# A change to a kernel

A Trainium2 kernel in raw Bass. Each change is traced through the code before it is run; then its result is given, and at the end why.

## The inputs

From the reference program:

~~~python
kernel_name = 'mk_prb_d1_jaxref_r4_85c1eb'
~~~

The reference program's inputs, by name, type and shape:

~~~text
L0_attn_x: float32 [4, 512, 512]
L0_attn_w_in: float32 [512, 2320]
L0_attn_conv_w: float32 [1280, 4]
L0_attn_conv_b: float32 [1280]
L0_attn_dt_bias: float32 [16]
L0_attn_A_log: float32 [16]
L0_attn_D: float32 [16]
L0_attn_norm_w: float32 [1024]
L0_attn_w_out: float32 [1024, 512]
L0_ffn_W1: float32 [2048, 512]
L0_ffn_W2: float32 [512, 2048]
L0_ffn_W3: float32 [2048, 512]
~~~

## The kernel

This version passes the check below. Parts that the changes do not touch are left out, as marked.

~~~python
import numpy as np
import concourse.bass as bass
from concourse import mybir
from contextlib import ExitStack
FP32, FP16, BF16, I32 = mybir.dt.float32, mybir.dt.float16, mybir.dt.bfloat16, mybir.dt.int32
ALU, ACT, AX = mybir.AluOpType, mybir.ActivationFunctionType, mybir.AxisListType
P = 128
NB, L, D = 4, 512, 512
KD = D // P
E, NH, HD, NS = 1024, 16, 64, 128
QE = E // P
CONV = E + 2 * NS
MC, MZ = CONV // P, E // P
TAPS = 4
NC = L // P
HF = 2048
JF = HF // P
EPS = 1e-5
HID = 2.0 ** -23
XS = 1024.0
NT = MC + MZ + 2 * JF
PARTS, W2R = 5, 4
AHEAD = 3
FREE_BANK = 3
DT = 2 * E + 2 * NS
B_TILE, C_TILE = QE, QE + 1
CONV_ORDER = [B_TILE, C_TILE] + list(range(QE))
G0 = 4
N_FRONT = MC + MZ
G1_PIECES = ((4, 8), (8, 12), (12, 16), (16, 18))
QUADS = 2 * JF // 4
QUADS_EARLY = 3
G1_ACT, G1_DVE = 3, 3
WARM = (32, 8)
FIRST = ("B G1S C C0 G1N C1 Z0 DT C2 DTL Z1 C3 Z2 SUM C4 Z3 WOL F0 C5 F1 Z4 SQ0 F2 C6 F3 Z5 F4 QS0 C7 F5 SQ1 Z6 F6 Z7 F7 QS1 E0 A0").split()
SPLITS = {0: ()}
FRONT = "CZCCZCZCZCZCPCZCZCPZ"
FIRST_AT = ([("WOQ", q, q + 1) for q in range(8)] + [("WOS", 0, 10)] +
# ... lines 39 to 43 left out
STEP_FIRST = {"T": (4, 12, 20, 29), "X": (6, 15, 24, 32), "S": (7, 15, 24, 33), "R": (9, 18, 26, 35), "E": (None, 10, 18, 27),
              "Y": (9, 17, 26, 34), "N": (12, 21, 28, 36), "Q": (12, 21, 28, 36), "V": (14, 23, 30, 38), "W": (19, 25, 31, 40),
              "ROW": (15, 24, 31, 39)}
PREP_FIRST = {"LN": 35, "XT": 42, "DT": 43, "DTL": 43, "SUM": 48}
STEP_AT = {
# ... lines 49 to 60 left out
PREP_AT = {"LN": 35, "XT": 40, "DT": 41, "DTL": 41, "SUM": 48}
def first_front():
    tokens = []
    for t in FIRST:
        head = t if t in ("G1S", "G1N") or not t[-1].isdigit() else t[:-1]
        i = 0 if head == t else int(t[-1])
        tokens.append(("C", B_TILE) if t == "B" else ("C", C_TILE) if t == "C" else (head, i))
    return tokens
# ... lines 69 to 84 left out
    steps = [(at if b else PREP_FIRST.get(kind, at), 0, (kind, b + 1)) for kind, at in PREP_AT.items() if b + 1 < NB]
# ... lines 86 to 91 left out
    for at, _, item in sorted(steps):
# ... lines 93 to 96 left out
WEIGHTS, EVICTED = ("C", "Z", "A", "U"), ("C", "Z", "A", "U", "H")
SCHEDULES = [make_schedule(b) for b in range(NB)]
STREAMS = [[key for key in s if key[0] in WEIGHTS] for s in SCHEDULES]
POS = [{key: n for n, key in enumerate(s)} for s in STREAMS]
LAST = SCHEDULES[NB - 1]
assert all(s == STREAMS[1] for s in STREAMS[1:])
def make_evictions():
    order = [(b, key) for b, s in enumerate(SCHEDULES) for key in s if key[0] in EVICTED]
    return {k: n for n, k in enumerate(order)}
EVICTION = make_evictions()
def make_banks(b):
    users = [key for key in SCHEDULES[b] if key[0] in WEIGHTS]
    at = SCHEDULES[b].index(("T", 0))
    wide = sum(key[0] in WEIGHTS for key in SCHEDULES[b][:at]) - 4
    banks, holder, ring = {}, {}, [4, 5, 0, 1, 2] if b else [0, 1, 2, 4, 5]
    for n, key in enumerate(users):
        if n == wide:
            ring = [i for i in ring if i < FREE_BANK]
        banks[key] = (ring[0], holder.get(ring[0]))
        holder[ring[0]] = key
        ring.append(ring.pop(0))
    return banks
def last_in(b, *numbers):
    return [key for key, (number, _) in BANKS[b].items() if number in numbers][-1]
BANKS = [make_banks(b) for b in range(NB)]
def make_tanhs(b):
    stream, keys = STREAMS[b], []
    for n, key in enumerate(stream):
        keys += [key] * (key[0] in "ZA") + [stream[n - 1]] * (n > 0 and stream[n - 1][0] == "C")
    return keys
TANH_KEYS = [make_tanhs(b) for b in range(NB)]
TANH = [{key: n for n, key in enumerate(keys)} for keys in TANH_KEYS]
NTANH = len(TANH[0])
C_ORDER = {i: n for n, i in enumerate(CONV_ORDER)}
def splits_at(p):
    if p < max(SPLITS):
        return SPLITS.get(p, ())
    return SPLITS.get(p, (p + AHEAD,) if p + AHEAD < NT else ())
def raw_loads():
    places = {}
    for quad in range(4):
        places[2 * quad + 2] = [(quad, 0)]
        places[2 * quad + 10] = [(quad, 1)]
    for place, load in ((13, (4, 0)), (15, (4, 1)), (20, (5, 0)), (28, (5, 1)), (30, (6, 0)), (32, (6, 1)), (35, (7, 0)), (36, (7, 1))):
        places.setdefault(place, []).append(load)
    return places
RAW_LOADS = raw_loads()
class Signal:
    def __init__(self, sem, per_batch, start):
        self.sem, self.per_batch, self.start = sem, per_batch, start
    def at(self, nb, i):
        assert nb * self.per_batch + self.start + i >= 0
        return nb * self.per_batch + (self.start + i + 1)
class Steps:
    def __init__(self, sem):
        self.sem, self.n = sem, 0
    def step(self, ins):
        ins.then_inc(self.sem, 1)
        self.n += 1
        return self.n
def build(nc, x, w_in, w_dt, w1, w3, w2, w_out, conv_w, conv_b, dt_bias, a_log, d_cols, norm_w, consts, out):
    w2_mid = nc.dram_tensor("w2_mid", (P, JF, D), FP32, kind="Internal").ap()
    w2_parts = nc.dram_tensor("w2_parts", (JF, P, 2 * D), FP16, kind="Internal").ap()
    w_parts = nc.dram_tensor("w_parts", (NT, P, 2 * KD * P), FP16, kind="Internal").ap()
    cs_rows = nc.dram_tensor("cs_rows", (NB, NC, NH, P), FP32, kind="Internal").ap()
    ecs_rows = nc.dram_tensor("ecs_rows", (NB, NC, NH, P), FP32, kind="Internal").ap()
    ctx = ExitStack()
    with ctx:
        def sb(name, shape, dt=FP32):
            return ctx.enter_context(nc.sbuf_tensor(name, shape, dt))
        def sem(name):
            return ctx.enter_context(nc.semaphore(name))
        con = sb("con", [P, 4 * P])
        ident, tri_le, tri_gt, ones = (con[:, i * P:(i + 1) * P] for i in range(4))
        cmean = sb("cmean", [P, 1])
# ... lines 172 to 191 left out
        def view(words, dt=FP32):
            a = arena[:, used[0]:used[0] + words]
            used[0] += words
            return a if dt == FP32 else a.bitcast(dt)
        def cut(v, n):
            return v.rearrange("p (a b) -> p a b", a=n)
        def at(start, words):
            return arena[:, start:start + words]
        hid_at = used[0]
        hid_hi, hid_lo = cut(view(JF * L // 2, FP16), JF), cut(view(JF * L // 2, FP16), JF)
        XT = cut(view(MC * L), MC)
# ... lines 203 to 206 left out
        Xdt, Xdec, ecsb, state, t1, XD, y = (view(E) for _ in range(7))
        Bs, Gm = view(P), view(P)
        sqr, small = view(P), view(9)
# ... lines 210 to 232 left out
        xr = [view(D) for _ in range(2)]
# ... lines 234 to 239 left out
        rstd, nmr, rp1, nmr_cur, rp1_cur = (view(NC) for _ in range(5))
        assert used[0] <= arena_words
        TILE = KD * P
        CHUNK = 4 * TILE
# ... lines 244 to 260 left out
        def raw_load_view(quad, kind):
            if quad in (4, 7):
                return w2s_raw[:, kind]
            if quad == 5:
                return raw_pair if kind == 0 else hid_raw[:, :, 5]
            if quad == 6:
                return hid_raw[:, :, 6 + kind]
            return hid_raw[:, kind, 2 * quad:2 * quad + 2]
        def front_raw(p):
            return raw[p] if p < 2 else staged[:, p - 2, :].rearrange("p (k m) -> p k m", k=KD)
        def raw_tile(p):
            if p < N_FRONT:
                return front_raw(p)
            quad, n = divmod(p - N_FRONT, 4)
            return raw_load_view(quad, n % 2)[:, n // 2].rearrange("p (k m) -> p k m", k=KD)
        ps = ctx.enter_context(nc.psum_tensor("ps", [P, 8 * L], FP32))
        def bank(i, n=1):
            return ps[:, i * L:(i + n) * L]
# ... lines 279 to 288 left out
        d_parts = [sem(f"d_parts{i}") for i in range(PARTS)]
        d_w2s = [sem(f"d_w2s{i}") for i in range(W2R)]
        d_xraw, d_cst, d_csbc, d_ecsb, d_out = sem("d_xraw"), sem("d_cst"), sem("d_csbc"), sem("d_ecsb"), sem("d_out")
        d_xr = [sem(f"d_xr{i}") for i in range(2)]
        sq_g0, sq_g1, sq_g1_dve, sq_wo = (
            sem(n) for n in ("sq_g0", "sq_g1", "sq_g1_dve", "sq_wo"))
        sq_w2 = sem("sq_w2")
        guards = sem("guards")
        norm_sums, warm_ok = sem("norm_sums"), sem("warm_ok")
        scale_g0, scale_g1, scale_13, scale_w2, scale_wo = (
            sem(n) for n in ("scale_g0", "scale_g1", "scale_13", "scale_w2", "scale_wo"))
        sq_quads, quad_sums, sq_w2_dve = sem("sq_quads"), sem("quad_sums"), sem("sq_w2_dve")
        xn_pool, xn_dve = sem("xn_pool"), sem("xn_dve")
        wdt_h, wdt_l, wo_h, wo_l, alog_e = sem("wdt_h"), sem("wdt_l"), sem("wo_h"), sem("wo_l"), sem("alog_e")
        f_done, f_out_ok, h_done, had_hi = (
            sem(n) for n in ("f_done", "f_out_ok", "h_done", "had_hi"))
        signals = []
        def signal(name, per_batch, start=0):
            signals.append(Signal(sem(name), per_batch, start))
            return signals[-1]
        w_hi = signal("w_hi", NT)
        w_lo = signal("w_lo", NT)
        tile_done = signal("tile_done", NT, PARTS)
        evac = signal("evac", 0)
        acc_ok = signal("acc_ok", MC)
# ... lines 314 to 326 left out
        pe_tot = signal("pe_tot", NC)
        pe_mean = signal("pe_mean", NC)
        pe_wout = signal("pe_wout", NC, 1)
        gm_ok = signal("gm_ok", NC)
# ... lines 331 to 334 left out
        esub_ok = signal("esub_ok", NC, 1)
        emin_ok = signal("emin_ok", NC)
        eexp_ok = signal("eexp_ok", NC)
        m_ok = signal("m_ok", NC)
        t1_ok = signal("t1_ok", NC - 1, 1)
        t2_ok = signal("t2_ok", NC - 1)
        state0_ok = signal("state0_ok", 1)
        sdec_ok = signal("sdec_ok", NC - 2)
        state_ok = signal("state_ok", NC - 2)
        diag_read = signal("diag_read", NC, 1)
        ygate_ok = signal("ygate_ok", NC)
        sq_ok = signal("sq_ok", NC)
        sqr_ok = signal("sqr_ok", NC)
        mean_read = signal("mean_read", NC)
        yscl_ok = signal("yscl_ok", NC)
        yh_ok = signal("yh_ok", NC)
        yl_ok = signal("yl_ok", NC)
        mamba_evac = signal("mamba_evac", NC, 1)
        guess_ok = signal("guess_ok", NC)
        root_ok = signal("root_ok", NC)
        ln_ok = signal("ln_ok", 1)
        xn_ok = signal("xn_ok", NC)
        pe_xt = signal("pe_xt", NC)
        xh_ok = signal("xh_ok", NC)
        xl_ok = signal("xl_ok", NC)
        pe_dt = signal("pe_dt", 1)
        dt_raw = signal("dt_raw", 1)
        dt_exp = signal("dt_exp", 1)
        dt_u = signal("dt_u", 2)
        dt_ln = signal("dt_ln", 1)
        dt_a = signal("dt_a", 1)
        pe_sums = signal("pe_sums", 1)
        pe_cst = signal("pe_cst", 1)
# ... lines 368 to 370 left out
        dve_steps, act_steps, pool_steps = sem("dve_steps"), sem("act_steps"), sem("pool_steps")
        N_PAR = 6
        def evicted(b, key):
            return evac.at(0, EVICTION[b, key])
        def weight_tile(key):
            kind, i = key
            return w1[i] if kind == "A" else w3[i]
        def group(p):
            return IN0 if p < G0 else IN1 if p < N_FRONT else W13 + (p - N_FRONT) // 4
        def tile_bank(b, key):
            return bank(BANKS[b][key][0])
        def out_bank(c):
            return (bank(FREE_BANK), bank(FREE_BANK)) if c < NC - 1 else (bank(5), bank(5))
        block = ctx.enter_context(nc.Block())
        def quad_tile(quad, kind, n):
            return N_FRONT + 4 * quad + 2 * n + kind
        def load_raw(sp, quad, kind):
            if quad < 4:
                sp.wait_ge(w_lo.sem, w_lo.at(0, 8 * kind + 2 * quad + 3))
            elif quad == 5:
                sp.wait_ge(w_lo.sem, w_lo.at(0, 1 if kind == 0 else quad_tile(2, 1, 1)))
            elif quad == 6:
                sp.wait_ge(w_lo.sem, w_lo.at(0, quad_tile(3, 1, kind)))
            elif quad == 7:
                sp.wait_ge(w_lo.sem, w_lo.at(0, quad_tile(4, kind, 1)))
            src = (w1, w3)[kind]
            sp.dma_start(raw_load_view(quad, kind), src[2 * quad:2 * quad + 2].rearrange("n p c -> p n c")).then_inc(d_quad[quad], 16)
        def load_w2_raw(sp, k):
            sp.dma_start(w2_pair[k].rearrange("p (n d) -> p n d", n=2),
                         w2[2 * k:2 * k + 2].rearrange("n p d -> p n d")).then_inc(d_w2r[k], 16)
        def load_h(sp, j):
            if j >= W2R:
                sp.wait_ge(h_done, j - W2R + 1)
            sp.dma_start(h_raw[j % W2R], w2_mid[:, j, :]).then_inc(d_h[j % W2R], 16)
        def store_parts(sp, p):
            sp.wait_ge(w_lo.sem, w_lo.at(0, p))
            sp.dma_start(w_parts[POS[1][STREAMS[0][p]]], parts[p % PARTS]).then_inc(d_wst[p % PARTS], 16)
        def load_parts(sp, g):
            sp.wait_ge(tile_done.sem, tile_done.at(0, g - PARTS))
            if g < NT + PARTS:
                first = POS[0][STREAMS[1][g - NT]]
                sp.wait_ge(d_wst[g % PARTS], (NT // PARTS) * 16)
                sp.wait_ge(d_wst[first % PARTS], (first // PARTS + 1) * 16)
            sp.dma_start(parts[g % PARTS], w_parts[g % NT]).then_inc(d_parts[g % PARTS], 16)
        def load_w2(sp, b, j):
            sp.wait_ge(w2_used.sem, w2_used.at(b, j - W2R))
            sp.dma_start(w2s[j % W2R], w2_parts[j].rearrange("p (a d) -> p a d", a=2)).then_inc(d_w2s[j % W2R], 16)
        @block.sync
        def _(sp):
# ... lines 420 to 431 left out
            for b in range(NB):
                for kind, i in SCHEDULES[b]:
# ... lines 434 to 464 left out
                    elif kind == "XL":
                        if b == 0:
                            sp.wait_ge(wo_l, QE)
                        sp.wait_ge(pe_xt.sem, pe_xt.at(b, NC - 1))
                        sp.dma_start(xraw, x[b + 1].rearrange("(t p) d -> p t d", p=P)).then_inc(d_xraw, 16)
# ... lines 470 to 481 left out
        def three(out_ap, lhs, rhs, n):
            for i in range(n):
                for s, (a, c) in enumerate(((0, 0), (0, 1), (1, 0))):
                    ins = nc.tensor.matmul(out_ap, lhs(i, a), rhs(i, c), start=(i == 0 and s == 0),
                                           stop=(i == n - 1 and s == 2))
            return ins
        def xt_bank(nb, t):
            return bank((6, 7, 5, 6)[t] if nb == 1 else 4 + t)
        def pe_transposes(pe, nb, quarters=range(NC)):
            for t in quarters:
                if nb > 0:
                    pe.wait_ge(xn_ok.sem, xn_ok.at(nb - 1, t))
                elif t < NC - 1:
                    pe.wait_ge(xn_dve, t + 1)
                else:
                    pe.wait_ge(xn_pool, 1)
                if nb == 1 and t == 3:
                    pe.wait_ge(xl_ok.sem, xl_ok.at(nb, 0))
# ... lines 500 to 502 left out
        def pe_dt_proj(pe, nb):
            if nb == 0:
                pe.wait_ge(wdt_l, 1)
            pe.wait_ge(xl_ok.sem, xl_ok.at(nb, NC - 1))
            xs, ws = (xh, xl), (wdt_hi, wdt_lo)
            for t in range(NC):
                ins = three(bank(6)[:, t * NH:(t + 1) * NH], lambda k, a: xs[a][:, k, t * P:(t + 1) * P],
                            lambda k, c: ws[c][:, k, :], KD)
            ins.then_inc(pe_dt.sem, 1)
        def pe_cumsums(pe, nb):
            pe.wait_ge(dt_a.sem, dt_a.at(nb, 0))
            nc.tensor.matmul(bank(7)[:, 0:W4], tri_le, av, start=True, stop=True)
            nc.tensor.matmul(bank(7)[:, W4:2 * W4], tri_gt, av, start=True, stop=True)
            nc.tensor.matmul(bank(7)[:, 2 * W4:3 * W4], ones, av, start=True, stop=True).then_inc(pe_sums.sem, 1)
            for t in range(NC):
                ins = nc.tensor.matmul(bank(6)[0:NH, t * P:(t + 1) * P], av[:, t * NH:(t + 1) * NH], tri_le,
                                       start=True, stop=True)
            ins.then_inc(pe_cst.sem, 1)
        def pe_norm(pe, lo, hi, done):
            nc.tensor.matmul(bank(FREE_BANK)[:, 0:hi - lo], ones, row_sq[:, lo:hi], start=True, stop=True).then_inc(done, 1)
        @block.tensor
        def _(pe):
            def pe_warm(n):
                for _ in range(n):
                    nc.tensor.matmul(bank(0), warm[:, 0:P], warm, start=True, stop=True)
# ... lines 528 to 537 left out
            for b in range(NB):
                def claim(key):
                    bank_no, before = BANKS[b][key]
                    if before is not None:
                        pe.wait_ge(evac.sem, evicted(b, before))
                    elif bank_no < 3 and b > 0:
                        pe.wait_ge(ffn_evac.sem, ffn_evac.at(b, bank_no - NC))
                    elif bank_no >= 4 and b > 0:
                        pe.wait_ge(mamba_evac.sem, mamba_evac.at(b, -1))
                        if b == 1:
                            pe.wait_ge(evac.sem, evicted(0, ("H", JF - 1)))
                    return bank(bank_no)
# ... lines 550 to 572 left out
                for kind, i in SCHEDULES[b]:
# ... lines 574 to 592 left out
                    elif kind == "QS":
# ... lines 594 to 602 left out
                        elif i == 5:
                            pe.wait_ge(yscl_ok.sem, yscl_ok.at(0, 0))
                        elif i == 6:
                            pe.wait_ge(mean_read.sem, mean_read.at(0, 0))
# ... lines 607 to 615 left out
                    elif kind == "H":
# ... lines 617 to 621 left out
                        pe.wait_ge(d_h[i % W2R], 16 * (i // W2R + 1))
                        nc.tensor.matmul(bank(4), had_b, h_raw[i % W2R], start=True, stop=True).then_inc(h_done, 1)
                    elif kind == "WOS":
                        pe.wait_ge(scale_13, 4)
                        pe.wait_ge(sq_wo, QE)
                        pe_norm(pe, SQ_WO, SQ_WO + 9, norm_sums)
                    elif kind == "T":
# ... lines 629 to 640 left out
                        ins.then_inc(pe_x.sem, 1)
                        nc.tensor.transpose(bank(6)[:, 0:P], XT[:, B_TILE, cols], ident).then_inc(pe_b.sem, 1)
                        nc.tensor.matmul(bank(7)[:, 0:P], XT[:, B_TILE, cols], XT[:, C_TILE, cols],
                                         start=True, stop=True).then_inc(pe_g.sem, 1)
                    elif kind == "S":
                        pe.wait_ge(bs_ok.sem, bs_ok.at(b, c))
# ... lines 647 to 656 left out
                        if c < NC - 1:
                            pe.wait_ge(xdec_ok.sem, xdec_ok.at(b, c))
                            for h in range(2):
                                ins = nc.tensor.matmul(bank(4 + h), Bs, Xdec[:, h * L:(h + 1) * L], start=True, stop=True)
                            ins.then_inc(pe_state.sem, 1)
                    elif kind == "Y":
# ... lines 663 to 665 left out
                        for h in range(NH):
                            r, q = HD * (h % 2), h // 2
                            ins = nc.tensor.matmul(bank(6, 2)[r:r + HD, q * P:(q + 1) * P], Xdt[:, h * HD:(h + 1) * HD],
                                                   Eb[:, h, :], start=True, stop=True)
                        ins.then_inc(pe_diag.sem, 1)
                    elif kind == "N":
                        pe.wait_ge(sq_ok.sem, sq_ok.at(b, c))
                        if c == 0:
                            pe.wait_ge(ffn_evac.sem, ffn_evac.at(b, FREE_BANK - NC))
                            if b == 0:
                                pe.wait_ge(scale_wo, 1)
                        else:
                            pe.wait_ge(mamba_evac.sem, mamba_evac.at(b, c - 1))
                        nc.tensor.matmul(out_bank(c)[0][:, 0:1], ones, ssum, start=True, stop=True).then_inc(pe_tot.sem, 1)
                    elif kind == "V":
                        pe.wait_ge(sqr_ok.sem, sqr_ok.at(b, c))
                        if b == 0 and c == 1:
                            pe.wait_ge(scale_13, QUADS)
                        nc.tensor.matmul(out_bank(c)[0][:, 1:2], sqr, cmean[:], start=True, stop=True).then_inc(pe_mean.sem, 1)
                    elif kind == "W":
                        if b == 0 and c == 0:
                            pe.wait_ge(wo_l, QE)
                            pe.wait_ge(scale_13, 7)
                        pe.wait_ge(yl_ok.sem, yl_ok.at(b, c))
                        pe.wait_ge(mean_read.sem, mean_read.at(b, c))
                        ys = (yh, yl)
                        three(out_bank(c)[1], lambda q, a: ys[a][:, q, :], lambda q, d: wos[d][:, q, :], QE).then_inc(pe_wout.sem, 1)
                    elif kind == "G":
                        pe.wait_ge(hid_l.sem, hid_l.at(b, i))
                        if b == 0:
                            pe.wait_ge(evac.sem, evicted(0, ("H", i)))
# ... lines 697 to 699 left out
                        for t in (0, FREE_BANK, 1, 2) if i < JF - 1 else range(NC):
# ... lines 701 to 704 left out
                            for s, (a, d) in enumerate(((0, 0), (0, 1), (1, 0))):
                                ins = nc.tensor.matmul(bank(t), hw[a][:, i, t * P:(t + 1) * P], w2s[i % W2R][:, d, :],
                                                       start=(i == 0 and s == 0), stop=(i == JF - 1 and s == 2),
                                                       skip_group_check=True)
                            if i == JF - 1 and t < NC - 1:
                                ins.then_inc(down_done.sem, 1)
# ... lines 711 to 719 left out
        def act_xn(act, nb):
            act.wait_ge(ln_ok.sem, ln_ok.at(nb, 0))
            for t in range(NC):
                nc.scalar.activation(xraw[:, t, :], xraw[:, t, :], ACT.Identity, bias=nmr[:, t:t + 1],
                                     scale=rstd[:, t:t + 1]).then_inc(xn_ok.sem, 1)
        def act_xh(act, nb, quarters=range(NC)):
            for t in quarters:
                act.wait_ge(pe_xt.sem, pe_xt.at(nb, t))
                nc.scalar.activation(xh[:, :, t * P:(t + 1) * P], xt_bank(nb, t).rearrange("p (k n) -> p k n", k=KD),
                                     ACT.Copy, scale=XS).then_inc(xh_ok.sem, 1)
        def act_dt(act, steps, nb):
            act.wait_ge(dt_raw.sem, dt_raw.at(nb, 0))
            k = steps.step(nc.scalar.activation(de, dr, ACT.Abs))
            act.wait_ge(steps.sem, k)
            nc.scalar.activation(de, de, ACT.Exp, scale=-1.0).then_inc(dt_exp.sem, 1)
        def act_ln(act, nb):
            act.wait_ge(dt_u.sem, dt_u.at(nb, 0))
            nc.scalar.activation(dl, du, ACT.Ln).then_inc(dt_ln.sem, 1)
# ... lines 738 to 752 left out
        def _(act):
# ... lines 754 to 763 left out
            def square(junk, w, column, done):
                nc.scalar.activation(junk, w, ACT.Square, accum_out=row_sq[:, column:column + 1]).then_inc(done, 1)
# ... lines 766 to 773 left out
            def split_hi(p):
                if p < N_FRONT:
                    act.wait_ge(scale_g0 if p < G0 else scale_g1, 1)
                else:
                    act.wait_ge(scale_13, (p - N_FRONT) // 4 + 1)
                act.wait_ge(tile_done.sem, tile_done.at(0, p - PARTS))
                if p >= PARTS:
                    act.wait_ge(d_wst[p % PARTS], (p // PARTS) * 16)
                n = group(p)
                nc.scalar.activation(part_hi[p % PARTS], raw_tile(p), ACT.Copy, scale=scl[:, n:n + 1]).then_inc(w_hi.sem, 1)
            act_xh(act, 0, (0, 1))
            split_hi(0)
            act_xh(act, 0, (2, 3))
            for p in range(1, G0):
                split_hi(p)
            nc.scalar.activation(wdt_hi[:], wdt_raw, ACT.Copy, scale=scl[:, IN0:IN0 + 1]).then_inc(wdt_h, 1)
            act.wait_ge(d_par, 16 * N_PAR)
            nc.scalar.activation(nega[:], nega[:], ACT.Exp).then_inc(alog_e, 1)
# ... lines 792 to 795 left out
            for b in range(NB):
                def tanh_slot(key):
                    n = TANH[b][key]
                    if n < 2:
                        if b > 0:
                            act.wait_ge(evac.sem, evicted(b - 1, STREAMS[b - 1][NT - 1]))
                        return tb[n % 2]
                    kind, i = TANH_KEYS[b][n - 2]
                    if kind == "C":
                        act.wait_ge(xt_done.sem, xt_done.at(b, C_ORDER[i]))
                    else:
                        act.wait_ge(evac.sem, evicted(b, (kind, i)))
                    return tb[n % 2]
                def finish(key):
# ... lines 810 to 812 left out
                    if kind == "C":
# ... lines 814 to 820 left out
                        nc.scalar.activation(acc[n % 3], src, ACT.Identity, scale=cw[:, i, TAPS - 1:TAPS],
                                             bias=cb[:, i:i + 1]).then_inc(acc_ok.sem, 1)
                    elif kind in "ZA":
                        slot = tanh_slot(key)
                        act.wait_ge(tile_done.sem, tile_done.at(b, p))
                        nc.scalar.activation(slot, src, ACT.Tanh, scale=f_half[:, 0:1] if kind == "Z" else f_13[:, i // 2:i // 2 + 1]).then_inc(tanh_ok.sem, 1)
                    else:
                        if i == 0:
# ... lines 829 to 836 left out
                for kind, i in SCHEDULES[b]:
# ... lines 838 to 871 left out
                    elif kind == "H":
# ... lines 873 to 876 left out
                        else:
                            act.wait_ge(w2_used.sem, w2_used.at(0, i - W2R))
                            act.wait_ge(d_w2st[i % W2R], 16 * (i // W2R))
                        nc.scalar.activation(w2s[i % W2R][:, 0, :], bank(4), ACT.Copy, scale=f_had[:, i // 2:i // 2 + 1]).then_inc(had_hi, 1)
                    elif kind == "WOQ":
                        act.wait_ge(d_wo, 16)
# ... lines 883 to 886 left out
                    elif kind == "WOH":
                        act.wait_ge(scale_wo, 1)
                        nc.scalar.activation(wo_hi[:, i, :], wo_raw[:, i, :], ACT.Copy, scale=nws[:, i:i + 1]).then_inc(wo_h, 1)
                    elif kind == "E":
                        if b == 0 and c == 0:
# ... lines 892 to 899 left out
                        if c > 0:
                            act.wait_ge(t1_ok.sem, t1_ok.at(b, c - 2))
                            for r in range(2):
                                act.dma_start(ecsb[HD * r:HD * r + HD, :].rearrange("p (q l) -> p q l", q=QE),
                                              ecs_rows[b, c].rearrange("(q r) l -> r q l", r=2)[r].partition_broadcast(HD)).then_inc(d_ecsb, 16)
                    elif kind == "T":
                        if b == 0 and c == 0:
                            act.wait_ge(sq_quads, 2 * QUADS_EARLY)
                        act.wait_ge(mamba_evac.sem, mamba_evac.at(b, max(c - 2, -1)))
                        act.dma_start(xr[c % 2], x[b, c * P:(c + 1) * P, :]).then_inc(d_xr[c % 2], 16)
                        act.wait_ge(pe_b.sem, pe_b.at(b, c))
                        nc.scalar.activation(Bs, bank(6)[:, 0:P], ACT.Copy).then_inc(bs_ok.sem, 1)
# ... lines 912 to 915 left out
                        if c == 0:
                            act.wait_ge(pe_state.sem, pe_state.at(b, 0))
                            nc.scalar.activation(state, bank(4, 2), ACT.Copy).then_inc(state0_ok.sem, 1)
                    elif kind == "Y":
                        if b == 0 and c == 0:
                            act.wait_ge(d_mid[0], 16 * (JF // 4))
                        act.wait_ge(ygate_ok.sem, ygate_ok.at(b, c))
                        nc.scalar.activation(t1, y, ACT.Square, accum_out=ssum).then_inc(sq_ok.sem, 1)
                    elif kind == "N":
                        act.wait_ge(yscl_ok.sem, yscl_ok.at(b, c))
                        act.wait_ge(pe_wout.sem, pe_wout.at(b, c - 1))
                        nc.scalar.activation(yh, y.rearrange("p (q l) -> p q l", q=QE), ACT.Copy, scale=yscl).then_inc(yh_ok.sem, 1)
                    elif kind == "LN":
                        act_xn(act, i)
                    elif kind == "XT":
                        act_xh(act, i)
                    elif kind == "DT":
                        act_dt(act, steps, i)
                    elif kind == "DTL":
                        act_ln(act, i)
                    elif kind == "SUM":
                        act_sums(act, steps, i)
            act.wait_ge(d_cst, NB * 32)
        def rsqrt(dve, steps, v, r, tmp, vh):
            k = steps.step(nc.vector.tensor_scalar(tmp.bitcast(I32), v.bitcast(I32), 1, None, ALU.logical_shift_right))
# ... lines 941 to 968 left out
        def dve_xl(dve, nb, quarters=range(NC)):
            for t in quarters:
                dve.wait_ge(xh_ok.sem, xh_ok.at(nb, t))
                nc.vector.scalar_tensor_tensor(out=xl[:, :, t * P:(t + 1) * P], in0=xt_bank(nb, t).rearrange("p (k n) -> p k n", k=KD),
                                               scalar=XS, in1=xh[:, :, t * P:(t + 1) * P], op0=ALU.mult,
                                               op1=ALU.subtract).then_inc(xl_ok.sem, 1)
        def heads(v):
            return v.rearrange("p (c h) -> p c h", c=NC)
        def dve_dt(dve, steps, nb):
            dve.wait_ge(pe_dt.sem, pe_dt.at(nb, 0))
            nc.vector.scalar_tensor_tensor(out=heads(dr), in0=heads(bank(6)[:, 0:W4]), scalar=f_in[:, 0:1],
                                           in1=dtb[:].unsqueeze(1).to_broadcast([P, NC, NH]), op0=ALU.mult,
                                           op1=ALU.add).then_inc(dt_raw.sem, 1)
        def dve_dt_late(dve, steps, nb):
            dve.wait_ge(dt_u.sem, dt_u.at(nb, 1))
            k = steps.step(nc.vector.reciprocal(dm, du))
            dve.wait_ge(steps.sem, k)
            k = steps.step(nc.vector.tensor_tensor(dm, dm, de, ALU.mult))
            dve.wait_ge(dt_ln.sem, dt_ln.at(nb, 0))
            k2 = steps.step(nc.vector.scalar_tensor_tensor(out=dl, in0=dr, scalar=0.0, in1=dl, op0=ALU.max, op1=ALU.add))
            dve.wait_ge(steps.sem, k2)
            k = steps.step(nc.vector.tensor_tensor(dtv, dl, dm, ALU.subtract))
            dve.wait_ge(steps.sem, k)
            nc.vector.tensor_tensor(heads(av), heads(dtv), nega[:].unsqueeze(1).to_broadcast([P, NC, NH]),
                                    ALU.mult).then_inc(dt_a.sem, 1)
        @block.vector
        def _(dve):
            steps = Steps(dve_steps)
            nc.vector.memset(row_sq[:], 2.0 ** -60).then_inc(guards, 1)
            def to_scale(n, sums, op):
                v, h = total[:, n:n + 1], half[:, n:n + 1]
                k = steps.step(nc.vector.tensor_reduce(out=v, in_=sums, axis=AX.X, op=op))
                dve.wait_ge(steps.sem, k)
                k = steps.step(nc.vector.tensor_scalar(h.bitcast(I32), v.bitcast(I32), 1, 0x3F800000, ALU.logical_shift_right,
                                                       ALU.bitwise_and))
                dve.wait_ge(steps.sem, k)
                steps.step(nc.vector.tensor_scalar(scl[:, n:n + 1].bitcast(I32), h.bitcast(I32), -1, 204 << 23, ALU.mult, ALU.add))
                k = steps.step(nc.vector.tensor_scalar(inv[:, n:n + 1].bitcast(I32), h.bitcast(I32), 1, 50 << 23, ALU.mult, ALU.add))
                dve.wait_ge(steps.sem, k)
            dve_ln(dve, steps, 0)
            dve.wait_ge(ln_ok.sem, ln_ok.at(0, 0))
            for t in range(NC - 1):
                nc.vector.tensor_scalar(xraw[:, t, :], xraw[:, t, :], rstd[:, t:t + 1], nmr[:, t:t + 1], ALU.mult,
                                        ALU.add).then_inc(xn_dve, 1)
            dve.wait_ge(norm_sums, 1)
            to_scale(IN0, bank(FREE_BANK)[:, 0:4], ALU.add)
            dve.nop().then_inc(scale_g0, 1)
            def split_lo(p):
                dve.wait_ge(w_hi.sem, w_hi.at(0, p))
                n = group(p)
                nc.vector.scalar_tensor_tensor(out=part_lo[p % PARTS], in0=raw_tile(p), scalar=scl[:, n:n + 1],
                                               in1=part_hi[p % PARTS], op0=ALU.mult, op1=ALU.subtract).then_inc(w_lo.sem, 1)
# ... lines 1021 to 1046 left out
            for b in range(NB):
                def silu_conv(key):
                    n = TANH[b][key]
                    dve.wait_ge(tanh_ok.sem, tanh_ok.at(b, n))
                    nc.vector.scalar_tensor_tensor(out=XT[:, key[1], :], in0=tb[n % 2], scalar=1.0,
                                                   in1=acc[C_ORDER[key[1]] % 3], op0=ALU.add,
                                                   op1=ALU.mult).then_inc(xt_done.sem, 1)
# ... lines 1054 to 1075 left out
                        nc.vector.scalar_tensor_tensor(out=gz[:, i, :], in0=tb[tanh[key] % 2], scalar=1.0, in1=src,
                                                       op0=ALU.add, op1=ALU.mult).then_inc(evac.sem, 1)
                    elif kind == "A":
                        dve.wait_ge(tanh_ok.sem, tanh_ok.at(b, tanh[key]))
                        dve.wait_ge(hid_l.sem, hid_l.at(b, max(i - 2, -1)))
                        nc.vector.scalar_tensor_tensor(out=hs[i % 2], in0=tb[tanh[key] % 2], scalar=1.0, in1=src,
                                                       op0=ALU.add, op1=ALU.mult).then_inc(evac.sem, 1)
                    else:
                        dve.wait_ge(tile_done.sem, tile_done.at(b, p))
                        dve.wait_ge(evac.sem, evicted(b, ("A", i)))
                        nc.vector.scalar_tensor_tensor(out=hs[i % 2], in0=src, scalar=HID / (2 * XS * XS), in1=hs[i % 2],
                                                       op0=ALU.mult, op1=ALU.mult).then_inc(evac.sem, 1)
                steps.step(nc.vector.tensor_copy(rp1_cur, rp1))
                steps.step(nc.vector.tensor_copy(nmr_cur, nmr))
                for kind, i in SCHEDULES[b]:
                    c = i
                    if kind in WEIGHTS:
                        p = POS[b][kind, i]
                        if b == 0:
                            for q in splits_at(p):
                                split_lo(q)
                        finish((kind, i))
                        if kind != "C" and p > 1 and STREAMS[b][p - 2][0] == "C":
                            silu_conv(STREAMS[b][p - 2])
                    elif kind == "G1S":
                        dve.wait_ge(norm_sums, 2)
                        to_scale(IN1, bank(FREE_BANK)[:, 0:5], ALU.add)
                        k = steps.step(nc.vector.tensor_scalar(f_half[:], inv[:, IN1:IN1 + 1], 0.5 / XS, None, ALU.mult))
                        dve.wait_ge(steps.sem, k)
                        k = steps.step(nc.vector.tensor_scalar(cw[:, 2:QE, :], cw[:, 2:QE, :], f_half[:, 0:1], None, ALU.mult))
                        dve.wait_ge(steps.sem, k)
                        dve.nop().then_inc(scale_g1, 1)
# ... lines 1108 to 1114 left out
                    elif kind == "QS":
# ... lines 1116 to 1118 left out
                        elif i == 5:
                            dve.wait_ge(pe_mean.sem, pe_mean.at(0, 0))
                        n = W13 + i
                        if i == 3:
# ... lines 1123 to 1165 left out
                    elif kind == "S":
                        if c > 0:
                            dve.wait_ge(pe_off.sem, pe_off.at(b, c - 1))
                            dve.wait_ge(d_ecsb, (b * (NC - 1) + c) * 32)
                            nc.vector.tensor_tensor(t1, bank(6, 2), ecsb, ALU.mult).then_inc(t1_ok.sem, 1)
                    elif kind == "R":
                        if 0 < c < NC - 1:
                            dve.wait_ge(pe_state.sem, pe_state.at(b, c))
                            dve.wait_ge(sdec_ok.sem, sdec_ok.at(b, c - 1))
                            nc.vector.tensor_tensor(state, bank(4, 2), state, ALU.add).then_inc(state_ok.sem, 1)
                    elif kind == "Y":
                        dve.wait_ge(pe_diag.sem, pe_diag.at(b, c))
                        if c > 0:
                            dve.wait_ge(t2_ok.sem, t2_ok.at(b, c - 1))
                        else:
                            dve.wait_ge(xd_ok.sem, xd_ok.at(b, c))
                        nc.vector.tensor_tensor(y, bank(6, 2), XD, ALU.add).then_inc(diag_read.sem, 1)
                        dve.wait_ge(diag_read.sem, diag_read.at(b, c))
                        y3 = y.rearrange("p (q l) -> p q l", q=QE)
                        nc.vector.scalar_tensor_tensor(out=y3, in0=y3, scalar=f_half[:, 0:1], in1=gz[:, :, c * P:(c + 1) * P],
                                                       op0=ALU.mult, op1=ALU.mult).then_inc(ygate_ok.sem, 1)
                    elif kind == "Q":
                        dve.wait_ge(sq_ok.sem, sq_ok.at(b, c))
                        nc.vector.tensor_reduce(out=sqr, in_=t1.rearrange("p (q l) -> p l q", q=QE), axis=AX.X,
                                                op=ALU.add).then_inc(sqr_ok.sem, 1)
                    elif kind == "N":
                        dve.wait_ge(pe_tot.sem, pe_tot.at(b, c))
                        k = steps.step(nc.vector.tensor_copy(ytot, out_bank(c)[0][:, 0:1]))
                        dve.wait_ge(steps.sem, k)
                        k = steps.step(nc.vector.tensor_scalar(yhalf.bitcast(I32), ytot.bitcast(I32), 1, 0x3F800000,
                                                               ALU.logical_shift_right, ALU.bitwise_and))
                        dve.wait_ge(steps.sem, k)
                        nc.vector.tensor_scalar(yscl.bitcast(I32), yhalf.bitcast(I32), -1, 204 << 23, ALU.mult,
                                                ALU.add).then_inc(yscl_ok.sem, 1)
                        steps.step(nc.vector.tensor_scalar(yinv.bitcast(I32), yhalf.bitcast(I32), 1, 50 << 23, ALU.mult, ALU.add))
                    elif kind == "V":
                        y3 = y.rearrange("p (q l) -> p q l", q=QE)
                        dve.wait_ge(yh_ok.sem, yh_ok.at(b, c))
                        nc.vector.scalar_tensor_tensor(out=yl, in0=y3, scalar=yscl, in1=yh, op0=ALU.mult,
                                                       op1=ALU.subtract).then_inc(yl_ok.sem, 1)
                        dve.wait_ge(pe_mean.sem, pe_mean.at(b, c))
                        nc.vector.tensor_scalar(nv, out_bank(c)[0][:, 1:2], EPS, None, ALU.add).then_inc(mean_read.sem, 1)
                        dve.wait_ge(mean_read.sem, mean_read.at(b, c))
                        k = steps.step(nc.vector.tensor_scalar(ntmp.bitcast(I32), nv.bitcast(I32), 1, None, ALU.logical_shift_right))
                        steps.step(nc.vector.tensor_scalar(nmh, nv, -0.5, None, ALU.mult))
                        dve.wait_ge(steps.sem, k)
                        nc.vector.tensor_scalar(nr.bitcast(I32), ntmp.bitcast(I32), -1, 0x5F3759DF, ALU.mult,
                                                ALU.add).then_inc(guess_ok.sem, 1)
                    elif kind == "W":
                        dve.wait_ge(d_xr[c % 2], (b * (NC // 2) + (c // 2 + 1)) * 16)
                        k = steps.step(nc.vector.tensor_scalar(xr[c % 2], xr[c % 2], rp1_cur[:, c:c + 1], nmr_cur[:, c:c + 1],
                                                               ALU.mult, ALU.add))
                        dve.wait_ge(root_ok.sem, root_ok.at(b, c))
                        k = steps.step(nc.vector.tensor_scalar(row, nr, yinv, f_out[:, 0:1], ALU.mult, ALU.mult))
                        dve.wait_ge(steps.sem, k)
                        dve.wait_ge(pe_wout.sem, pe_wout.at(b, c))
                        if c == 0:
                            dve.wait_ge(d_out, b * (NC * 16) + 1)
                        nc.vector.scalar_tensor_tensor(out=racc[:, c, :], in0=out_bank(c)[1], scalar=row[:, 0:1], in1=xr[c % 2],
                                                       op0=ALU.mult, op1=ALU.add).then_inc(mamba_evac.sem, 1)
                    elif kind == "LN":
                        dve.wait_ge(d_xraw, i * 16)
                        dve_ln(dve, steps, i)
                    elif kind == "XT":
                        dve_xl(dve, i)
                    elif kind == "DT":
                        dve_dt(dve, steps, i)
                    elif kind == "DTL":
                        dve_dt_late(dve, steps, i)
# ... lines 1235 to 1244 left out
        def _(pool):
# ... lines 1246 to 1248 left out
            nc.gpsimd.tensor_scalar(xraw[:, NC - 1, :], xraw[:, NC - 1, :], rstd[:, NC - 1:NC], nmr[:, NC - 1:NC], ALU.mult,
                                    ALU.add).then_inc(xn_pool, 1)
            for b in range(NB):
                for kind, i in SCHEDULES[b]:
# ... lines 1253 to 1269 left out
                    elif kind == "T":
# ... lines 1271 to 1274 left out
                        nc.gpsimd.tensor_tensor(XD.rearrange("p (q l) -> p q l", q=QE), XT[:, 0:QE, c * P:(c + 1) * P],
                                                dcol[:].unsqueeze(2).to_broadcast([P, QE, P]), ALU.mult).then_inc(xd_ok.sem, 1)
                        if c < NC - 1:
                            pool.wait_ge(xdt_ok.sem, xdt_ok.at(b, c))
# ... lines 1279 to 1302 left out
                    elif kind == "S" and c > 0:
                        pool.wait_ge(t1_ok.sem, t1_ok.at(b, c - 1))
                        pool.wait_ge(xd_ok.sem, xd_ok.at(b, c))
                        nc.gpsimd.tensor_tensor(XD, XD, t1, ALU.add).then_inc(t2_ok.sem, 1)
                        if c < NC - 1:
                            nc.gpsimd.tensor_tensor(state.rearrange("p (h d) -> p h d", h=NH), state.rearrange("p (h d) -> p h d", h=NH),
                                                    tot[:, c * NH:(c + 1) * NH].unsqueeze(2).to_broadcast([P, NH, HD]),
                                                    ALU.mult).then_inc(sdec_ok.sem, 1)
def constants():
    k = np.arange(P)
    signs = 1.0 - 2.0 * (np.array([[bin(a & c).count("1") for c in k] for a in k]) % 2)
    sixteen = np.kron(signs[:16, :16], np.eye(8))
    return np.concatenate([np.eye(P), k[:, None] <= k[None, :], k[:, None] > k[None, :],
                           np.ones((P, P)), signs, sixteen], axis=1).astype(np.float32)
def kernel(L0_attn_x, L0_attn_w_in, L0_attn_conv_w, L0_attn_conv_b, L0_attn_dt_bias, L0_attn_A_log, L0_attn_D,
# ... lines 1318 to 1322 left out
    def tiled(w, columns):
        return np.stack([w[:, col:col + P].reshape(KD, P, P).transpose(1, 0, 2).reshape(P, KD * P) for col in columns])
# ... lines 1325 to 1327 left out
    def shuffled(w):
        return w.reshape(JF, 8, 16, D).transpose(0, 2, 1, 3).reshape(HF, D).T
# ... lines 1330 to 1346 left out
    args = [nc.dram_tensor(n, a.shape, mybir.dt.from_np(a.dtype), kind="ExternalInput").ap() for n, a in arrays.items()]
    out = nc.dram_tensor("out", (NB, L, D), FP32, kind="ExternalOutput").ap()
# ... lines 1349 to 1352 left out
~~~

## The check

Each version is built for the chip and then run in the instruction-level simulator with its race detector on. The run must end, and the outputs must be finite and agree with the reference within bounds. A version can fail by a data race, a semaphore race, a deadlock, NaN or inf, wrong values, a read of memory that it has not written, or a refusal by the build. The simulator fills memory that was never written with NaN and refuses most reads of bytes that still belong to an earlier tile.

## Change 1, to the kernel above

~~~diff
--- before.py
+++ after.py
@@ -298,7 +298,7 @@
         scale_g0, scale_g1, scale_13, scale_w2, scale_wo = (
             sem(n) for n in ("scale_g0", "scale_g1", "scale_13", "scale_w2", "scale_wo"))
         sq_quads, quad_sums, sq_w2_dve = sem("sq_quads"), sem("quad_sums"), sem("sq_w2_dve")
-        xn_pool, xn_dve = sem("xn_pool"), sem("xn_dve")
+        xn_pool, xn_dve, row_now = sem("xn_pool"), sem("xn_dve"), sem("row_now")
         wdt_h, wdt_l, wo_h, wo_l, alog_e = sem("wdt_h"), sem("wdt_l"), sem("wo_h"), sem("wo_l"), sem("alog_e")
         f_done, f_out_ok, h_done, had_hi = (
             sem(n) for n in ("f_done", "f_out_ok", "h_done", "had_hi"))
@@ -344,7 +344,7 @@
         diag_read = signal("diag_read", NC, 1)
         ygate_ok = signal("ygate_ok", NC)
         sq_ok = signal("sq_ok", NC)
-        sqr_ok = signal("sqr_ok", NC)
+        sqr_ok = sem("sqr_ok")
         mean_read = signal("mean_read", NC)
         yscl_ok = signal("yscl_ok", NC)
         yh_ok = signal("yh_ok", NC)
@@ -352,6 +352,7 @@
         mamba_evac = signal("mamba_evac", NC, 1)
         guess_ok = signal("guess_ok", NC)
         root_ok = signal("root_ok", NC)
+        xr_ok = signal("xr_ok", NC)
         ln_ok = signal("ln_ok", 1)
         xn_ok = signal("xn_ok", NC)
         pe_xt = signal("pe_xt", NC)
@@ -678,10 +679,20 @@
                             pe.wait_ge(mamba_evac.sem, mamba_evac.at(b, c - 1))
                         nc.tensor.matmul(out_bank(c)[0][:, 0:1], ones, ssum, start=True, stop=True).then_inc(pe_tot.sem, 1)
                     elif kind == "V":
-                        pe.wait_ge(sqr_ok.sem, sqr_ok.at(b, c))
+                        if b == 0:
+                            pe.wait_ge(sq_ok.sem, sq_ok.at(b, c))
+                            pe.wait_ge(yscl_ok.sem, yscl_ok.at(b, c))
+                        else:
+                            pe.wait_ge(sqr_ok, (b - 1) * NC + c + 1)
                         if b == 0 and c == 1:
                             pe.wait_ge(scale_13, QUADS)
-                        nc.tensor.matmul(out_bank(c)[0][:, 1:2], sqr, cmean[:], start=True, stop=True).then_inc(pe_mean.sem, 1)
+                        if b == 0:
+                            for q in range(QE):
+                                ins = nc.tensor.matmul(out_bank(c)[0][:, 1:2], t1[:, q * P:(q + 1) * P], cmean[:], start=(q == 0),
+                                                       stop=(q == QE - 1))
+                        else:
+                            ins = nc.tensor.matmul(out_bank(c)[0][:, 1:2], sqr, cmean[:], start=True, stop=True)
+                        ins.then_inc(pe_mean.sem, 1)
                     elif kind == "W":
                         if b == 0 and c == 0:
                             pe.wait_ge(wo_l, QE)
@@ -925,6 +936,11 @@
                         act.wait_ge(yscl_ok.sem, yscl_ok.at(b, c))
                         act.wait_ge(pe_wout.sem, pe_wout.at(b, c - 1))
                         nc.scalar.activation(yh, y.rearrange("p (q l) -> p q l", q=QE), ACT.Copy, scale=yscl).then_inc(yh_ok.sem, 1)
+                    elif kind == "W":
+                        act.wait_ge(d_xr[c % 2], (b * (NC // 2) + (c // 2 + 1)) * 16)
+                        act.wait_ge(row_now, b + 1)
+                        nc.scalar.activation(xr[c % 2], xr[c % 2], ACT.Identity, scale=rp1_cur[:, c:c + 1],
+                                             bias=nmr_cur[:, c:c + 1]).then_inc(xr_ok.sem, 1)
                     elif kind == "LN":
                         act_xn(act, i)
                     elif kind == "XT":
@@ -1085,8 +1101,8 @@
                         dve.wait_ge(evac.sem, evicted(b, ("A", i)))
                         nc.vector.scalar_tensor_tensor(out=hs[i % 2], in0=src, scalar=HID / (2 * XS * XS), in1=hs[i % 2],
                                                        op0=ALU.mult, op1=ALU.mult).then_inc(evac.sem, 1)
-                steps.step(nc.vector.tensor_copy(rp1_cur, rp1))
-                steps.step(nc.vector.tensor_copy(nmr_cur, nmr))
+                nc.vector.tensor_copy(rp1_cur, rp1)
+                nc.vector.tensor_copy(nmr_cur, nmr).then_inc(row_now, 1)
                 for kind, i in SCHEDULES[b]:
                     c = i
                     if kind in WEIGHTS:
@@ -1184,10 +1200,10 @@
                         y3 = y.rearrange("p (q l) -> p q l", q=QE)
                         nc.vector.scalar_tensor_tensor(out=y3, in0=y3, scalar=f_half[:, 0:1], in1=gz[:, :, c * P:(c + 1) * P],
                                                        op0=ALU.mult, op1=ALU.mult).then_inc(ygate_ok.sem, 1)
-                    elif kind == "Q":
+                    elif kind == "Q" and b > 0:
                         dve.wait_ge(sq_ok.sem, sq_ok.at(b, c))
                         nc.vector.tensor_reduce(out=sqr, in_=t1.rearrange("p (q l) -> p l q", q=QE), axis=AX.X,
-                                                op=ALU.add).then_inc(sqr_ok.sem, 1)
+                                                op=ALU.add).then_inc(sqr_ok, 1)
                     elif kind == "N":
                         dve.wait_ge(pe_tot.sem, pe_tot.at(b, c))
                         k = steps.step(nc.vector.tensor_copy(ytot, out_bank(c)[0][:, 0:1]))
@@ -1212,13 +1228,11 @@
                         nc.vector.tensor_scalar(nr.bitcast(I32), ntmp.bitcast(I32), -1, 0x5F3759DF, ALU.mult,
                                                 ALU.add).then_inc(guess_ok.sem, 1)
                     elif kind == "W":
-                        dve.wait_ge(d_xr[c % 2], (b * (NC // 2) + (c // 2 + 1)) * 16)
-                        k = steps.step(nc.vector.tensor_scalar(xr[c % 2], xr[c % 2], rp1_cur[:, c:c + 1], nmr_cur[:, c:c + 1],
-                                                               ALU.mult, ALU.add))
                         dve.wait_ge(root_ok.sem, root_ok.at(b, c))
                         k = steps.step(nc.vector.tensor_scalar(row, nr, yinv, f_out[:, 0:1], ALU.mult, ALU.mult))
                         dve.wait_ge(steps.sem, k)
                         dve.wait_ge(pe_wout.sem, pe_wout.at(b, c))
+                        dve.wait_ge(xr_ok.sem, xr_ok.at(b, c))
                         if c == 0:
                             dve.wait_ge(d_out, b * (NC * 16) + 1)
                         nc.vector.scalar_tensor_tensor(out=racc[:, c, :], in0=out_bank(c)[1], scalar=row[:, 0:1], in1=xr[c % 2],
~~~

### Trace

1. The hunks, in order.
   - A plain semaphore `row_now` is added.
   - `sqr_ok` changes from a `signal` to a bare semaphore.
   - A signal `xr_ok` (NC per batch, start 0) is added.
   - PE step "V": in batch 0 it waits `sq_ok` and `yscl_ok`, and runs eight accumulating matmuls of `t1` by `cmean` into column 1 of `out_bank(c)`. Later batches keep `sqr`, with a new count.
   - ACT gains a step "W" that updates `xr[c % 2]` from `rp1_cur` and `nmr_cur`.
   - The two DVE copies at batch start lose their `steps` increments, and the second increments `row_now`.
   - DVE step "Q" runs only for `b > 0`.
   - DVE step "W" loses its `xr` update and its `d_xr` wait, and gains a wait on `xr_ok`.

2. Counts of `sqr_ok`. DVE increments it once per Q for b = 1, 2, 3. PE waits `(b - 1) * NC + c + 1`: b=1, c=0 gives 1; b=2, c=1 gives 6; b=3, c=3 gives 12. The twelfth Q is exactly that one. All increments come from one engine in program order. In batch 0, "Q" falls through the chain; the last printed branches do not match it, and the tail (1235 to 1244) is left out.

3. Arithmetic of the new "V". The old form summed `t1` over q into `sqr[p, l]`, then multiplied by `cmean`. The new form adds eight products: lhsT `t1[:, q*128:(q+1)*128]` is [128,128], rhs is [128,1], output is [128,1]. `t1` holds E = 1024 words, so q=7 ends at 1024. `start` is true only at q=0 and `stop` only at q=7. The Trainium skill's PSUM page says `first_mm` clears the bits of the whole bank, keeps the data, and later matmuls add where the bit is set. PE runs these eight back to back, so no other group opens between them. Both operands are fp32 in SBUF, as `ssum` and `sqr` were. The value agrees up to rounding.

4. Does V meet DVE in the bank? N put its total in column 0 of the same bank, and DVE reads it with `tensor_copy(ytot, ...)`. The old wait was on Q, which followed that copy. The new wait `yscl_ok.at(b, c)` comes from an op that DVE issues only after waiting on the step of `yhalf`, itself after the wait on the `ytot` step. The bank has been read by then. For c=3 the bank is 5, with the same chain. Near c=0, `QS` 5 on PE waits `yscl_ok.at(0, 0)`, `QS` 6 waits `mean_read.at(0, 0)`, and DVE `QS` 5 waits `pe_mean.at(0, 0)`. The increment now sits on the last of the eight, so `pe_mean` still means PE has finished. The remaining QS lines are left out.

5. Is `t1` written before PE reads it? ACT `activation(t1, y, ACT.Square, ...)` increments `sq_ok`, and V waits `sq_ok.at(0, c)`. Yes.

6. Can `t1` be overwritten while PE still reads it? Formerly DVE read `t1` itself. Now DVE's write in step S, `tensor_tensor(t1, bank(6, 2), ecsb, ...)`, is guarded by `pe_off.at(b, c - 1)` and `d_ecsb`. Batch 0 positions: V at 14, 23, 30, 38; S at 15, 24, 33 for c = 1, 2, 3. So PE has V(0) at 14 before S(1) at 15, V(1) at 23 before S(2) at 24, V(2) at 30 before S(3) at 33. The line that increments `pe_off` is left out, but PE's S waits `bs_ok` first, and the product goes into the banks 6 and 7 that T's transpose and `pe_g` matmul occupied, so S (647 to 656) is the fitting place. The skill's TensorE page says matmuls start and complete in program order, so that increment follows V's reads.

7. The other writer of `t1` is ACT's Square of the next chunk. It waits `ygate_ok`, which follows `pe_diag` of chunk c+1. PE's Y is at 17, 26, 34, after V at 14, 23, 30. After V(3) at 38 the next Square needs `pe_diag` of batch 1, later on PE. DVE's S(c+1) write after ACT's Square is also ordered: ACT, `sq_ok`, PE V, `pe_off`, DVE. A junk use of `t1` by hidden `square` calls is not visible.

8. ACT "W", write side. `xr[c % 2]` is filled by a DMA issued in ACT's T(c). The wait is `(b*2 + c//2 + 1) * 16`: b=0, c=0 gives 16; b=0, c=3 gives 32; b=3, c=3 gives 128. Each parity gets two DMAs per batch, and the next one on a parity waits for `mamba_evac` of the earlier user, so the full count is reached only by the right DMA. The value `rp1_cur * x + nmr_cur` matches the removed DVE op. Scale and bias are [128,1] fp32 pointers, as `act_xn` uses with Identity.

9. `rp1_cur` and `nmr_cur` across engines. `row_now` reaches b+1 at the second copy of batch b, and ACT waits `b + 1`. Does it cover the first copy, which has no increment? Both are on DVE's FIFO; the skill's VectorE page says the next op starts only when the pipe empties, and the code uses the same form with `nmh` before `guess_ok`. For the overwrite: DVE W(b,3) waits `xr_ok.at(b, 3)` before batch b+1's copies, so ACT has finished reading.

10. `xr_ok.at(b, c)` is 4b+c+1, one increment per ACT W: 1 first, 7 at b=1, c=2, and 16 last. DVE's read of `xr` follows that wait. Refill of the slot waits `mamba_evac`, incremented by the DVE op that waited `xr_ok`. No race opens.

11. Deadlock: ACT's T(c+2) waits `mamba_evac.at(b, c)`, which now needs ACT's own W(c). If T(c+2) preceded W(c) on ACT, it would hang. Batch 0: W(0) at 19, T(2) at 20; W(1) at 25, T(3) at 29. Correct order. On `mamba_evac`, T(0) and T(1) of a batch wait only for the preceding batch. For b ≥ 1 the order is in `STEP_AT`, lines 49 to 60, left out. A tie would sort "T" first. The printed lines do not decide it.

12. Removed waits on DVE. `row` reads `yinv`, whose step was never waited by number; V's later steps were waited on, and `root_ok` follows. `d_xr` reaches DVE through ACT and `xr_ok`. `Steps.n` counts itself, so dropping three increments leaves no stale number.

13. Weighing: no fault is found in the printed lines. The riskiest new access is PE's read of `t1` in batch 0 against DVE's write in S(c+1); it closes by `dve.wait_ge(pe_off.sem, pe_off.at(b, c - 1))` with V ahead of S on PE. The remaining doubt is the unseen order of W(c) against N(c+1) and T(c+2) in later batches, which would be a hang. The forecast is a pass.

Verdict before the run: it passes the check (chance of passing: 77 in 100).

### Result

The version passed the check. It also gave the right result on a Trainium2 chip.

## Why change 1 passed

A near version failed with a data race:

~~~text
PsumBankConflict: PSUM bank conflict (core 0): PE WRITE(ps) and the earlier DVE READ(ps) both use PSUM bank 3, partitions 0-31, and nothing orders them: the earlier instruction is DVE instruction #259 and engine PE is only synchronized with DVE instructions through #258.
Prior Instruction I-8185 : DVE TensorCopy wait:S[pe_tot]>=2 out=[dt.float32@arena_set+29057:[[45670, 128], [1, 1]]] in=[dt.float32@ps_set+1536:[[4096, 128], [1, 1]]]  update:S[dve_steps]++1
[cut]
~~~

From that version to this one:

~~~diff
--- before.py
+++ after.py
@@ -682,4 +682,5 @@
                         if b == 0:
                             pe.wait_ge(sq_ok.sem, sq_ok.at(b, c))
+                            pe.wait_ge(yscl_ok.sem, yscl_ok.at(b, c))
                         else:
                             pe.wait_ge(sqr_ok, (b - 1) * NC + c + 1)
~~~

In batch 0 the new V writes column 1 of `out_bank(c)[0]`, which is bank 3 for the first three chunks, while DVE's step N reads column 0 of that bank with `nc.vector.tensor_copy(ytot, out_bank(c)[0][:, 0:1])`. Before the change V waited `sqr_ok`, incremented by DVE's Q; Q likely follows N in DVE's queue (part of the schedule builder is left out), so that wait also covered the copy. Removing Q in batch 0 removed that order, because `sq_ok` comes from ACT's Square, which waits `ygate_ok`: it covers DVE only up to the gate op of step Y, and N's copy comes after that.

The line that restores it is `pe.wait_ge(yscl_ok.sem, yscl_ok.at(b, c))`: `yscl` is issued after waits on the steps of `yhalf` and, before it, `ytot`.

The near version lacks only this line. Its message names the pair: a PE write and the TensorCopy waiting `S[pe_tot]>=2`, chunk 1 of batch 0, at offset 1536 = 3 * 512, bank 3. Chunk 0 was likely covered by the QS 5 wait on `yscl_ok.at(0, 0)`. The deciding rule stands in the message and the Trainium skill's PSUM page: two engines on one bank and quadrant must be ordered, even at different columns. The near version on a chip: not run.

The trace in hindsight. Step 4 decided it: it finds the lost Q order and closes it with the `yscl_ok` chain. Step 13 ranks the `t1` access as riskiest, though the near run broke at bank 3.

Step 9 is false where it cites "the next op starts only when the pipe empties": the VectorE page adds that an op not held starts earlier and that DRAIN is no data-visibility fence. The pass shows the checker accepts `row_now` on the second copy; the chip result was right.

Step 6 guesses where `pe_off` is incremented; steps 2, 7 and 11 leave hidden lines open. The run ended and passed, so the W and T order in later batches does not hang and no hidden `t1` use races in the checker.

To carry over. When a wait on one engine's semaphore is replaced by another engine's, list every earlier access of the first engine that the old wait also covered, reads of other columns of the same PSUM bank included, and find the wait that now orders each.
